# A change to a kernel

A Trainium2 kernel in raw Bass for eight cores. Each change is traced through the code before it is run; then its result is given, and at the end why.

## The inputs

From the reference program:

~~~python
kernel_name = 'mk_seq_postln_d1_jaxref_1024_be1316'
def setup_inputs(seed: int = 0):
    np.random.seed(seed)
    _w = jnp.asarray
    def _L0_attn_setup():
        import jax, jax.numpy as jnp
        import numpy as np
        SEQ_LEN = 2048
        DIM_EMB = 1024
        DIM_K = 1024
        DIM_V = 1024
        BATCH = 4
        key = jax.random.key(seed)
        kx, kq, kk, kv, ko = jax.random.split(key, 5)
        s = DIM_EMB ** (-0.5)
        return {'x': jax.random.normal(kx, (BATCH, SEQ_LEN, DIM_EMB), dtype=jnp.float32), 'Wq': jax.random.normal(kq, (DIM_EMB, DIM_K), dtype=jnp.float32) * s, 'Wk': jax.random.normal(kk, (DIM_EMB, DIM_K), dtype=jnp.float32) * s, 'Wv': jax.random.normal(kv, (DIM_EMB, DIM_V), dtype=jnp.float32) * s, 'Wo': jax.random.normal(ko, (DIM_V, DIM_V), dtype=jnp.float32) * DIM_V ** (-0.5)}
    _L0_attn_in = _L0_attn_setup()
    def _L0_ffn_setup():
        import jax, jax.numpy as jnp
        import numpy as np
        D_MODEL, D_FF, RANK = (1024, 4096, 256)
        B, S = (4, 4096)
        key = jax.random.key(seed)
        ks = jax.random.split(key, 7)
        return {'x': jax.random.normal(ks[0], (B, S, D_MODEL), dtype=jnp.float32), 'U1': jax.random.normal(ks[1], (D_MODEL, RANK), dtype=jnp.float32) * 0.02, 'V1': jax.random.normal(ks[2], (RANK, D_FF), dtype=jnp.float32) * 0.02, 'b1': jnp.zeros((D_FF,), dtype=jnp.float32), 'U2': jax.random.normal(ks[3], (D_FF, RANK), dtype=jnp.float32) * 0.02, 'V2': jax.random.normal(ks[4], (RANK, D_MODEL), dtype=jnp.float32) * 0.02, 'b2': jnp.zeros((D_MODEL,), dtype=jnp.float32)}
    _L0_ffn_in = _L0_ffn_setup()
    _d = {
        "L0_attn_x": _L0_attn_in["x"],
        "L0_attn_Wq": _L0_attn_in["Wq"],
        "L0_attn_Wk": _L0_attn_in["Wk"],
        "L0_attn_Wv": _L0_attn_in["Wv"],
        "L0_attn_Wo": _L0_attn_in["Wo"],
        "L0_ffn_U1": _L0_ffn_in["U1"],
        "L0_ffn_V1": _L0_ffn_in["V1"],
        "L0_ffn_b1": _L0_ffn_in["b1"],
        "L0_ffn_U2": _L0_ffn_in["U2"],
        "L0_ffn_V2": _L0_ffn_in["V2"],
        "L0_ffn_b2": _L0_ffn_in["b2"],
    }
    _x0 = _d["L0_attn_x"]
    _d["L0_attn_x"] = jax.random.normal(jax.random.fold_in(jax.random.key(seed), 1), (4, 8192, 1024), dtype=_x0.dtype)
    del _x0
    return _d
~~~

## The kernel

This version passes the check below. Parts that the changes do not touch are left out, as marked.

~~~python
import numpy as np
import contextlib
import concourse.bass as bass
import concourse.mybir as mybir
from concourse.bass_utils import run_bass_kernel_spmd
F32 = mybir.dt.float32
BF16 = mybir.dt.bfloat16
AF = mybir.ActivationFunctionType
ALU = mybir.AluOpType
AX = mybir.AxisListType
SCALE = 1.0 / 32.0
EPS = 1e-5
NEG = -1.0e30
NG = 8
LAST = NG - 1
# ... lines 16 to 21 stand in the diff
    return 2 * g + 2
def width(g, c, j):
    return 512 if c < 2 * g else 128 * (j + 1)
# ... lines 25 to 31 stand in the diff
    return "turn_dve" if j % 2 == 0 or (c == 0 and ffn_before(g)) else "turn_act"
def final_at(g):
# ... lines 34 to 39 stand in the diff
    ring, ring_out, acc, acc_out, count = {}, [], {}, [], {}
    def put(number, out, key, by):
        count[by] = count.get(by, 0) + 1
        number[key] = len(out)
        out.append((by, count[by]))
# ... lines 45 to 55 left out
    def turned_x(g, c, js=range(4)):
# ... lines 57 to 59 left out
    def turn(g, c, j):
        put(ring, ring_out, ("t", g, c, j), turn_by(g, c, j))
    def hidden(g):
        for rc in range(2):
            put(acc, acc_out, ("q2", g, rc), "q2_act" if rc == 0 else "q2_dve")
        for fc in range(32):
            put(ring, ring_out, ("h", g, fc), "gelu")
    def final(g, js):
        for j in js:
# ... lines 69 to 75 stand in the diff
    product("m", 1, range(6, 8))
    z(0, range(4))
    for f in range(4, 8):
        z(0, [f])
# ... lines 80 to 87 left out
    for g in range(NG):
        nt = chunks(g)
        order = turn_order(g)
# ... lines 91 to 96 left out
        for c in range(nt - 2):
            for j in range(4):
                turn(g, c + 2, j)
            if ffn_before(g):
                final(g - 1, [j for j in range(4) if final_at(g)[j] == c])
        if ffn_before(g):
# ... lines 103 to 132 stand in the diff
for _g in range(NG):
    for _c, _j in turn_order(_g):
        SCALED[(_g, _c, _j)] = len(SCALED) + 1
def stream_numbers():
    number, units = {}, 0
    used = [("full", RING[("s", 1, 3, 3)] + 1)] * 2 + [("acc", ACC[("av", 1, 7)] + 1)] * 3
    for g in range(2, NG):
# ... lines 140 to 143 left out
        order = [(e, u) for u in range(nu) for e in range(2)]
# ... lines 145 to 153 left out
STREAM, USED = stream_numbers()
# ... lines 155 to 168 left out
CAST = {p: ("cast_act", i + 1) for i, p in enumerate(QK[1::2] + X0[1::2])}
CAST.update({p: ("cast_dve", i + 1) for i, p in enumerate(QK[0::2] + X0[0::2])})
CAST.update({p: ("cast_pool", i + 1) for i, p in enumerate(VO + Y)})
def build_program():
    nc = bass.Bass("TRN2", target_bir_lowering=False)
    xt_d = nc.dram_tensor("xt", [16, 128, 4096], F32, kind="ExternalInput")
    xn_d = nc.dram_tensor("xn", [8, 8, 128, 1024], F32, kind="ExternalInput")
    xo_d = nc.dram_tensor("xo", [32, 128, 1024], F32, kind="ExternalInput")
    xg_d = nc.dram_tensor("xg", [8, 128, 1024], F32, kind="ExternalInput")
# ... lines 178 to 180 left out
    wo_d = nc.dram_tensor("wo", [1024, 1024], F32, kind="ExternalInput")
# ... lines 182 to 189 left out
    out_d = nc.dram_tensor("out", [32, 128, 1024], F32, kind="ExternalOutput")
# ... lines 191 to 194 left out
    with ctx:
        E = ctx.enter_context
        P = E(nc.sbuf_tensor("p_sb", [128, 32768], BF16))
        ring = E(nc.sbuf_tensor("x_ring", [128, SLOTS * 4096], BF16))
        wvo = E(nc.sbuf_tensor("wvo", [128, 8192], BF16))
        wf = E(nc.sbuf_tensor("wf", [128, 16384], BF16))
        u1_sb = E(nc.sbuf_tensor("u1_sb", [128, 2048], BF16))
        v2_sb = E(nc.sbuf_tensor("v2_sb", [128, 2048], BF16))
        zt = E(nc.sbuf_tensor("zt", [128, 4096], BF16))
        ot = E(nc.sbuf_tensor("ot", [128, 4096], BF16))
        x1 = E(nc.sbuf_tensor("x1", [128, 4096], F32))
        p1_sb = E(nc.sbuf_tensor("p1_sb", [128, 1024], BF16))
        q2_sb = E(nc.sbuf_tensor("q2_sb", [128, 1024], BF16))
        b2_sb = E(nc.sbuf_tensor("b2_sb", [128, 1024], F32))
        b1_sb = E(nc.sbuf_tensor("b1_sb", [128, 32], F32))
        msk = E(nc.sbuf_tensor("msk", [128, 256], BF16))
        idb = E(nc.sbuf_tensor("idb", [128, 128], BF16))
# ... lines 212 to 218 left out
        recip = E(nc.sbuf_tensor("recip", [128, 4], F32))
# ... lines 220 to 224 left out
        Y0, YR, XT1 = 8192, 16384, 16384
        wqt = P[:, 0:8192]
        wkt = P[:, 8192:16384]
        wvt = P[:, 16384:24576]
# ... lines 229 to 234 stand in the diff
        h_sb = ot
        wf32, ring32, wvo32, P32 = wf.bitcast(F32), ring.bitcast(F32), wvo.bitcast(F32), P.bitcast(F32)
        ot32, u132, v232 = ot.bitcast(F32), u1_sb.bitcast(F32), v2_sb.bitcast(F32)
        const32 = q2_sb.bitcast(F32)
        ps = [E(nc.psum_tensor(f"ps{i}", [128, 512], F32)) for i in range(8)]
        psb = [p.bitcast(BF16) for p in ps]
        S = lambda name: E(nc.semaphore(name))
        s_full, s_acc, s_unit = S("full"), S("acc"), S("unit")
        s_nm, s_nmf, s_fac, s_scaled = S("nm"), S("nmf"), S("fac"), S("scaled")
        s_x16, s_u2 = S("x16"), S("u2")
        s_mv1, s_rs1, s_mv2, s_rs2, s_ln2 = S("mv1"), S("rs1"), S("mv2"), S("rs2"), S("ln2")
        out_of = {n: S("o_" + n) for n in (
# ... lines 247 to 254 left out
        d_out = [S(f"d_out{g}") for g in range(NG)]
# ... lines 256 to 268 left out
        def row(g, j):
            if g == 1:
                return P32[:, XT1 // 2 + j * 1024:XT1 // 2 + (j + 1) * 1024]
            if g == LAST:
                at = slot(STREAM[("v", g, 5, 1) if j < 2 else ("v", g, 6, 0)]) * 2048 + (j % 2) * 1024
                return ring32[:, at:at + 1024]
            return x1[:, j * 1024:(j + 1) * 1024]
        def half(g, j, h):
            return row(g, j)[:, h * 512:(h + 1) * 512]
# ... lines 278 to 298 left out
        def cast_done(eng, piece):
            by, val = CAST[piece]
            eng.wait_ge(cast_by[by], val)
        def halves(a, h):
            return a.rearrange("p (k f) -> p k f", k=2)[:, :, h * 512:(h + 1) * 512]
        def cast_to(piece):
# ... lines 305 to 311 left out
            if what == "o":
                at = h * 4096 + k * 512
# ... lines 314 to 318 left out
        def cast_from(eng, piece):
            what, k, h = piece
            src, sem, val = staged(piece)
# ... lines 322 to 326 left out
            if what == "y" and k >= 4:
                tile_full(eng, ("w", 0, 7))
            return src if h is None else src.rearrange("p (k f) -> p k f", k=2)
        def turned_to(g, c, j, h):
            t, cols, at = (ring, SLOTS * 4096, 0) if g == 0 else (P, 32768, XT1)
            return bass.AP(t, at + c * 4096 + h * 2048 + j * 128, [[cols, 128], [512, 4], [1, 128]])
        def turned_row(j, h):
            return bass.AP(x1t, h * 2048 + j * 128, [[4096, 128], [512, 4], [1, 128]])
        def tile_full(eng, key):
            if key in RING:
                eng.wait_ge(s_full, RING[key] + 1)
                return ps[RING[key] % RB]
            eng.wait_ge(s_acc, ACC[key] + 1)
            return ps[RB + ACC[key] % 2]
        blk = E(nc.Block("main"))
        @blk.gpsimd
        def _(g):
            def cast(p):
                src = cast_from(g, p)
                g.tensor_copy(cast_to(p), src).then_inc(cast_by["cast_pool"], 1)
# ... lines 347 to 358 left out
            def norm2(gi):
                for j in range(4):
                    rstd_of(4 + j, s_mv2, s_rs2, 4 * gi + j + 1)
            g.memset(mhalf[:, :], -0.5)
            g.drain().then_inc(s_const, 1)
# ... lines 364 to 372 left out
            g.dma_start(out=b1_sb[:, :], in_=b1_d.ap()[:, :]).then_inc(d_v1, 16)
            for rc in range(2):
                g.dma_start(out=v2_sb[:, rc * 1024:(rc + 1) * 1024],
                            in_=v2_d.ap()[rc * 128:(rc + 1) * 128, :]).then_inc(d_v2, 16)
            g.dma_start(out=b2_sb[:, :], in_=b2_d.ap()[:, :]).then_inc(d_v2, 16)
# ... lines 378 to 380 left out
            for rc in range(2):
                g.dma_start(out=v1_sb[:, rc * 4096:(rc + 1) * 4096],
                            in_=v1_d.ap()[rc * 128:(rc + 1) * 128, :]).then_inc(d_v1, 16)
# ... lines 384 to 391 left out
            for gi in range(NG):
                norm1(gi)
                if gi + 2 < NG:
                    g.wait_ge(s_full, RING[("s", gi + 1, chunks(gi + 1) - 1, 3)] + 1)
                    if gi > 0:
# ... lines 397 to 410 stand in the diff
                n, off = slot_of(key)
                by, val = USED[n - SLOTS]
                s.wait_ge(used_by[by], val)
                return n, off
# ... lines 415 to 428 left out
            def load_piece(piece):
                what, k, h = piece
                dst, sem, val = staged(piece)
                if what in "xy":
                    i = k if what == "x" else 4 + k
                    src = xo_d.ap()[k if what == "x" else 4 + k] if k < 4 else xg_d.ap()[
# ... lines 435 to 441 left out
                s.dma_start(out=dst, in_=src).then_inc(sem, 16)
# ... lines 443 to 507 left out
        def _(t):
            def claim(key):
                if key in RING:
                    n = RING[key]
                    if n >= RB:
                        by, val = RING_OUT[n - RB]
                        t.wait_ge(out_of[by], val)
                    return n % RB
                n = ACC[key]
                if n >= 2:
                    by, val = ACC_OUT[n - 2]
                    t.wait_ge(out_of[by], val)
                return RB + n % 2
            def bank_of(key):
                return RING[key] % RB if key in RING else RB + ACC[key] % 2
            def emptied(key):
                by, val = RING_OUT[RING[key]] if key in RING else ACC_OUT[ACC[key]]
                t.wait_ge(out_of[by], val)
# ... lines 526 to 604 left out
            def values_chunk(g, e, c, ks=range(4)):
# ... lines 606 to 613 left out
                for k in ks:
                    q0 = 0 if c < 2 * g else k * 128
                    p0 = c * 2048 + k * 512
                    mm = t.matmul(ps[b][:, q0:512], vs[:, off + k * step:off + k * step + 128],
# ... lines 618 to 621 left out
                if c == end:
                    mm.then_inc(s_acc, 1)
                elif c % 8 == 7:
                    mm.then_inc(s_unit, 1)
            def turned_x(g, c, js):
                if g == 0:
                    rows, at = ring, 8192 + c * 4096
                else:
                    rows, at = (ring, YR) if c == 0 else (P, Y0)
                for j in js:
                    cast_done(t, ("xy"[g], 4 * c + j, None))
                    for h in range(2):
                        b = claim(("xp", g, c, j, h))
                        for k in range(4):
                            c0 = at + j * 1024 + (h * 4 + k) * 128
                            mm = t.transpose(psb[b][:, k * 128:(k + 1) * 128],
                                             rows[:, c0:c0 + 128], idb[:, :])
                        mm.then_inc(s_full, 1)
# ... lines 640 to 645 stand in the diff
                                emptied(("av", g, e))
                            mm = t.matmul(ps[b][:, :], ot[:, e * 512 + j * 128:e * 512 + (j + 1) * 128],
# ... lines 648 to 655 stand in the diff
                        for k in range(4):
                            c0 = j * 1024 + (h * 4 + k) * 128
                            mm = t.transpose(psb[b][:, k * 128:(k + 1) * 128],
                                             x16[:, c0:c0 + 128], idb[:, :])
                        mm.then_inc(s_full, 1)
            def narrow(g, rc):
                if rc == 0:
                    if g == 0:
                        t.wait_ge(d_u1, 16 * 8)
                    for j in range(4):
                        for h in range(2):
                            emptied(("xt", g, j, h))
                b = claim(("p1", g, rc))
                for k in range(8):
                    mm = t.matmul(ps[b][:, :], u1_sb[:, k * 256 + rc * 128:k * 256 + (rc + 1) * 128],
                                  x1t[:, k * 512:(k + 1) * 512], start=(k == 0), stop=(k == 7))
                mm.then_inc(s_full, 1)
            def hidden_part(g, fc, rc):
                mm = t.matmul(ps[bank_of(("h", g, fc))][:, :],
                              v1_sb[:, rc * 4096 + fc * 128:rc * 4096 + (fc + 1) * 128],
                              p1_sb[:, rc * 512:(rc + 1) * 512], start=(rc == 0), stop=(rc == 1))
                if rc == 1:
                    mm.then_inc(s_full, 1)
            def down(g, fc):
                emptied(("h", g, fc))
                for rc in range(2):
                    b = claim(("q2", g, rc)) if fc == 0 else bank_of(("q2", g, rc))
                    mm = t.matmul(ps[b][:, :], u2_sb[:, fc * 256 + rc * 128:fc * 256 + (rc + 1) * 128],
                                  h_sb[:, (fc % 8) * 512:(fc % 8 + 1) * 512],
                                  start=(fc == 0), stop=(fc == 31))
                    if fc == 31:
# ... lines 687 to 693 stand in the diff
                    emptied(("p1", g, rc))
                    for fc in range(LAG):
                        if rc == 0:
                            claim(("h", g, fc))
                        hidden_part(g, fc, rc)
                if g == 0:
                    t.wait_ge(d_u2, 16 * 4)
                for fc in range(LAG, 32):
                    claim(("h", g, fc))
                    for rc in range(2):
# ... lines 704 to 710 stand in the diff
                if g == 0 and j == 0:
                    t.wait_ge(d_v2, 16 * 3)
# ... lines 713 to 719 stand in the diff
                                      v2_sb[:, rc * 1024 + h * 512:rc * 1024 + (h + 1) * 512],
                                      start=(rc == 0), stop=(rc == 1))
                    mm.then_inc(s_full, 1)
            def turned(g, c):
                for j in range(4):
# ... lines 725 to 731 stand in the diff
                    for e in range(2):
# ... lines 733 to 751 stand in the diff
                        values_chunk(g, e, c)
            m_by_rows(0, range(8))
            m_by_rows(1, range(4))
            for e in range(4, 6):
# ... lines 756 to 760 left out
            for f in range(8):
                if f % 4 == 0:
                    t.wait_ge(out_of["m_act"], 4 + f)
                    t.wait_ge(out_of["m_dve"], 4 + f)
# ... lines 765 to 780 left out
            for g in range(NG):
                if g > 0:
                    sums(g)
                else:
# ... lines 785 to 790 left out
                    t.wait_ge(out_of["w_act"], 8)
                    t.wait_ge(out_of["w_dve"], 8)
                project(g)
                if g < LAST:
                    if g + 1 == LAST:
# ... lines 796 to 821 stand in the diff
                src = tile_full(sc, key)
                sc.activation(dst, src[:, :], AF.Copy, scale=scale).then_inc(out_of[by], 1)
            def exps(g, ti):
                c = score_chunks(g)[ti]
                for i, j in enumerate(row_order(ti)):
# ... lines 827 to 829 left out
                    sc.wait_ge(s_nm, n)
                    k = j * 16 + ti
                    sc.activation(blocks(c, j, w // 128),
                                  b[:, 0:w].rearrange("p (n k) -> p n k", k=128),
                                  AF.Exp, bias=nm[:, k:k + 1], scale=1.0,
                                  accum_out=rs[:, k:k + 1]).then_inc(out_of["exp"], 1)
                    if ti == chunks(g) - 1:
                        sc.wait_ge(s_nmf, 4 * g + j + 1)
                        sc.activation(fac[:, j * 16:j * 16 + ti + 1], nm[:, j * 16:j * 16 + ti + 1],
                                      AF.Exp, bias=nmf[:, j:j + 1], scale=-1.0).then_inc(s_fac, 1)
# ... lines 840 to 847 left out
            def cast(p):
                src = cast_from(sc, p)
                sc.activation(cast_to(p), src, AF.Copy).then_inc(cast_by["cast_act"], 1)
            def turned_x(g, c, js):
                for j in js:
                    if xp_by(j, 0) == "xp_act":
                        tile_full(sc, ("xp", g, c, j, 0))
                        b = psb[RING[("xp", g, c, j, 0)] % RB]
                        sc.activation(turned_to(g, c, j, 0), b[:, 0:512].rearrange("p (n k) -> p n k", k=128),
                                      AF.Copy).then_inc(out_of["xp_act"], 1)
            def turn_out(g, c, j):
                n = width(g, c, j) // 128
                tile_full(sc, ("t", g, c, j))
# ... lines 861 to 875 stand in the diff
                if g == 0:
                    sc.wait_ge(d_v1, 16 * 3)
                for fc in range(32):
                    b = tile_full(sc, ("h", g, fc))
                    if fc >= 8:
                        sc.wait_ge(s_u2, 31 * g + fc - 7)
                    sc.activation(h_sb[:, (fc % 8) * 512:(fc % 8 + 1) * 512], b[:, :],
                                  AF.Gelu_apprx_tanh, bias=b1_sb[:, fc:fc + 1]
# ... lines 884 to 889 stand in the diff
            m_out(0, (0, 2))
            cast(QK[13])
            m_out(0, (4, 6))
            cast(QK[15])
# ... lines 894 to 914 left out
            for g in range(NG):
                nt = chunks(g)
# ... lines 917 to 926 left out
                if g < LAST:
# ... lines 928 to 931 left out
                    if g + 1 == 4:
                        sc.wait_ge(d_out[1], 64)
                    if g + 1 == 6:
                        sc.wait_ge(d_ms, 16)
# ... lines 936 to 952 stand in the diff
                for e in es:
                    src = tile_full(v, ("m", h, e))
                    v.tensor_scalar(m_sb[:, e * 1024 + h * 512:e * 1024 + (h + 1) * 512],
                                    src[:, :], SCALE, None, ALU.mult).then_inc(out_of["m_dve"], 1)
            def w_out(h, e):
                src = tile_full(v, ("w", h, e))
                v.tensor_copy(wvo[:, e * 1024 + h * 512:e * 1024 + (h + 1) * 512], src[:, :]
                              ).then_inc(out_of["w_dve"], 1)
            def cast(p):
                src = cast_from(v, p)
                v.tensor_copy(cast_to(p), src).then_inc(cast_by["cast_dve"], 1)
            def row_max(g, ti, j):
                c = score_chunks(g)[ti]
                src = tile_full(v, ("s", g, ti, j))
                k = j * 16 + ti
                v.tensor_reduce(nm[:, k:k + 1], src[:, 0:width(g, c, j)], AX.X, ALU.max,
                                negate=True).then_inc(s_nm, 1)
                if ti == chunks(g) - 1:
                    v.drain()
                    v.tensor_reduce(nmf[:, j:j + 1], nm[:, j * 16:j * 16 + ti + 1], AX.X, ALU.min
                                    ).then_inc(s_nmf, 1)
            def rescale(g, c, j):
                ti = score_chunks(g).index(c)
                pv = blocks(c, j, width(g, c, j) // 128)
                v.wait_ge(s_fac, 4 * g + j + 1)
                v.tensor_scalar(pv, pv, fac[:, j * 16 + ti:j * 16 + ti + 1], None, ALU.mult
                                ).then_inc(s_scaled, 1)
            def denominators(g):
                vt = lambda a: bass.AP(a, 0, [[64, 128], [16, 4], [1, chunks(g)]])
                v.tensor_tensor(vt(frs), vt(fac), vt(rs), ALU.mult)
                v.drain()
                v.tensor_reduce(den[:, :], vt(frs), AX.X, ALU.add)
                v.drain()
                v.reciprocal(recip[:, :], den[:, :])
            def turn_out(g, c, j):
                n = width(g, c, j) // 128
                tile_full(v, ("t", g, c, j))
                b = psb[RING[("t", g, c, j)] % RB]
                v.tensor_copy(blocks(c, j, n), b[:, 0:n * 128].rearrange("p (n k) -> p n k", k=128)
                              ).then_inc(out_of["turn_dve"], 1)
            def statistics(g, j, col, s_mv):
                v.drain()
                for h in range(2):
                    v.bn_stats(bst[:, j * 12 + h * 6:j * 12 + (h + 1) * 6], half(g, j, h))
                v.drain()
                v.bn_aggr(mv[:, 2 * col:2 * col + 2], bst[:, j * 12:j * 12 + 12])
                v.drain()
                v.tensor_scalar(vpe[:, col:col + 1], mv[:, 2 * col + 1:2 * col + 2], EPS, None,
                                ALU.add).then_inc(s_mv, 1)
            def norm(dst, g, j, col):
                return v.tensor_scalar(dst, row(g, j), mv[:, 2 * col:2 * col + 1], rstd[:, col:col + 1],
                                       ALU.subtract, ALU.mult)
            def ln1_out(g, j):
                v.wait_ge(s_rs1, 4 * g + j + 1)
                norm(x16[:, j * 1024:(j + 1) * 1024], g, j, j).then_inc(s_x16, 1)
            def residual_piece(g, k):
                if k < 4:
                    norm(row(g, k), g, k, k)
                else:
                    if k == 4:
                        v.drain()
                        if g == 0:
                            v.wait_ge(d_v2, 16 * 3)
                    v.tensor_tensor(row(g, k - 4), row(g, k - 4), b2_sb[:, :], ALU.add)
            def ln2_statistics(g, j):
                statistics(g, j, 4 + j, s_mv2)
            def ln2_out(g, j):
                v.wait_ge(s_rs2, 4 * g + j + 1)
                norm(row(g, j), g, j, 4 + j).then_inc(s_ln2, 1)
            def ln2_pieces(g, ks):
                for k in ks:
                    if k < 4:
                        ln2_statistics(g, k)
                    else:
                        ln2_out(g, k - 4)
            def turned_x(g, c, js):
                for j in js:
                    for h in range(2):
                        if xp_by(j, h) == "xp_dve":
                            tile_full(v, ("xp", g, c, j, h))
                            b = psb[RING[("xp", g, c, j, h)] % RB]
# ... lines 1034 to 1044 stand in the diff
                v.tensor_copy(ot[:, e * 512:(e + 1) * 512], src[:, :]).then_inc(out_of["ot_dve"], 1)
            def narrow_out(g, rc):
                src = tile_full(v, ("p1", g, rc))
                v.tensor_copy(p1_sb[:, rc * 512:(rc + 1) * 512], src[:, :]).then_inc(out_of["p1_dve"], 1)
            def narrow_sums_out(g):
                src = tile_full(v, ("q2", g, 1))
                v.tensor_copy(q2_sb[:, 512:1024], src[:, :]).then_inc(out_of["q2_dve"], 1)
            def final_out(g, j):
                for h in range(2):
# ... lines 1054 to 1059 stand in the diff
            cast(QK[14])
            m_out(0, (5, 7))
            cast(X0[0])
            m_out(1, (1, 3))
            cast(X0[2])
# ... lines 1065 to 1076 left out
            for e in range(8):
                if e % 2 == 1:
                    w_out(0, e)
                if e >= 4:
                    turn_out(0, *turn_order(0)[2 * e - 8])
            for e in range(1, 8, 2):
# ... lines 1083 to 1089 stand in the diff
                    narrow_sums_out(g - 1)
                    for c in range(1, nt):
                        for j in (0, 2):
                            turn_out(g, c, j)
                        for j in range(4):
# ... lines 1095 to 1099 left out
                    sums_out(g, 1)
                    ln2_pieces(g - 1, range(0, 3))
                    sums_out(g, 3)
                    ln2_pieces(g - 1, range(3, 6))
# ... lines 1104 to 1170 stand in the diff
           L0_ffn_U1, L0_ffn_V1, L0_ffn_b1, L0_ffn_U2, L0_ffn_V2, L0_ffn_b2):
    x = np.ascontiguousarray(np.asarray(L0_attn_x, dtype=np.float32))
    B, Sq, D = x.shape
    assert (B, Sq, D) == (4, 8192, 1024)
# ... lines 1175 to 1177 left out
    wo = np.ascontiguousarray(np.asarray(L0_attn_Wo, np.float32))
# ... lines 1179 to 1200 left out
        xt = np.ascontiguousarray(kt.transpose(0, 3, 2, 1)).reshape(16, 128, 4096)
# ... lines 1202 to 1218 left out
~~~

## The check

Each version is built for the chip and then run in the instruction-level simulator with its race detector on. The run must end, and the outputs must be finite and agree with the reference within bounds. A version can fail by a data race, a semaphore race, a deadlock, NaN or inf, wrong values, a read of memory that it has not written, or a refusal by the build. The simulator fills memory that was never written with NaN and refuses most reads of bytes that still belong to an earlier tile. The race detector takes semaphore waits and drains, with what follows from them, as order. Queue order serves between TensorE's matmuls and transposes, except in the row-tile case below; on another engine it does not order a compute instruction's write after an earlier compute instruction's read, whatever the distance. It also counts as data races, when nothing orders them, two engines on one PSUM bank and 32-partition quadrant, reads included; two matmuls from different row tiles of one tiling mode into one bank and quadrant; and two Pool instructions in which different Q7 cores both read or both write the same 16 partitions, the cores being counted from each operand's start partition. A wait on an engine's compute instruction covers its earlier compute instructions. Most reads of SBUF or PSUM bytes last written under another tensor's name are refused, padding included.

## Change 1, to the kernel above

~~~diff
--- before.py
+++ after.py
@@ -16,6 +16,7 @@
 RB = 6
 SLOTS = 5
 LAG = 5
+TURNS_AT, NARROW_AT, FINALS_AT, EMPTY_AT = {2: 11, 3: 14}, 23, {0: 39, 1: 43}, 31 + LAG
 def score_chunks(g):
     return [2 * g, 2 * g + 1] + list(range(2 * g))
 def chunks(g):
@@ -25,7 +26,7 @@
 def row_order(ti):
     return (3, 2, 1, 0) if ti == 0 else (0, 1, 2, 3)
 def ffn_before(g):
-    return 0 < g < LAST
+    return g > 0
 def turn_order(g):
     return [(c, j) for c in range(chunks(g)) for j in range(4)]
 def turn_by(g, c, j):
@@ -34,6 +35,8 @@
     return {0: 0, 1: 1, 2: 2 if g > 1 else "end", 3: "end"}
 def n_units(g):
     return (g + 4) // 4
+def xt_by(g, j, h):
+    return "xt_act" if h == 0 and (g < LAST or j < 2) else "xt_dve"
 def xp_by(j, h):
     return "xp_act" if h == 0 and j < 3 else "xp_dve"
 def psum_numbers():
@@ -69,7 +72,25 @@
             for h in range(2):
                 put(ring, ring_out, ("f", g, j, h), "r2")
     def narrow(g, rc):
-        put(ring, ring_out, ("p1", g, rc), "p1_dve" if g < LAST - 1 else "p1_act")
+        put(ring, ring_out, ("p1", g, rc), "p1_dve")
+    def turn_normed(g, js):
+        for j in js:
+            for h in range(2):
+                put(ring, ring_out, ("xt", g, j, h), xt_by(g, j, h))
+    def last_ffn():
+        for rc in range(2):
+            put(ring, ring_out, ("p1", LAST, rc, 0), "p1_act")
+        for s in range(2):
+            for rc in range(2):
+                put(acc, acc_out, ("q2", LAST, rc, s), "q2_act" if rc == 0 else "q2_dve")
+        for n in range(64):
+            put(ring, ring_out, ("h", LAST, n), "gelu")
+            turn_normed(LAST, [j for j in TURNS_AT if TURNS_AT[j] == n])
+            if n == NARROW_AT:
+                for rc in range(2):
+                    put(ring, ring_out, ("p1", LAST, rc, 1), "p1_dve")
+            final(LAST, [j for j in FINALS_AT if FINALS_AT[j] == n])
+        final(LAST, range(2, 4))
     product("m", 0, range(8), RB)
     product("m", 1, range(6))
     turned_x(0, 0)
@@ -103,30 +124,21 @@
             final(g - 1, [j for j in range(4) if final_at(g)[j] == "end"])
         for j in range(4):
             for h in range(2):
+                if g == LAST and (j, h) == (3, 1):
+                    turn_normed(g, range(2))
                 put(ring, ring_out, ("wo", g, j, h), "x1")
         if g < LAST:
             z(g + 1, range(7))
-        else:
-            hidden(g - 1)
-        for j in range(4):
-            for h in range(2):
-                put(ring, ring_out, ("xt", g, j, h), "xt_act" if h == 0 else "xt_dve")
-        if g < LAST:
+            turn_normed(g, range(4))
             z(g + 1, [7])
             scores(g + 1, range(chunks(g + 1)))
             narrow(g, 0)
             narrow(g, 1)
-            if ffn_before(g + 1):
-                hidden(g)
-                for j in range(4):
-                    turn(g + 1, 0, j)
+            hidden(g)
+            for j in range(4):
+                turn(g + 1, 0, j)
         else:
-            final(g - 1, [0, 1])
-            narrow(g, 0)
-            narrow(g, 1)
-            final(g - 1, [2, 3])
-            hidden(g)
-            final(g, range(4))
+            last_ffn()
     return ring, ring_out, acc, acc_out
 RING, RING_OUT, ACC, ACC_OUT = psum_numbers()
 SCALED = {}
@@ -229,6 +241,7 @@
         wo_sb = P[:, 8192:16384]
         m_sb = P[:, 24576:32768]
         x16 = P[:, 0:4096]
+        h_last = P[:, 4096:8192]
         v1_sb = wf[:, 0:8192]
         u2_sb = wf[:, 8192:16384]
         x1t = ot
@@ -397,14 +410,11 @@
                         cast_xt(2 * gi + 4)
                         cast_xt(2 * gi + 5)
                     cast_xn(gi + 2)
-                if gi == LAST - 1:
-                    continue
-                for n in [gi] if gi < LAST else [LAST - 1, LAST]:
-                    norm2(n)
-                    if n < LAST:
-                        for j in range(4):
-                            g.wait_ge(s_ln2, 4 * n + j + 1)
-                            g.dma_start(out=out_d.ap()[4 * n + j], in_=row(n, j)).then_inc(d_out[n], 16)
+                norm2(gi)
+                if gi < LAST:
+                    for j in range(4):
+                        g.wait_ge(s_ln2, 4 * gi + j + 1)
+                        g.dma_start(out=out_d.ap()[4 * gi + j], in_=row(gi, j)).then_inc(d_out[gi], 16)
         @blk.sync
         def _(s):
             def claim(key):
@@ -640,6 +650,8 @@
             def project(g):
                 for j in range(4):
                     for h in range(2):
+                        if g == LAST and (j, h) == (3, 1):
+                            turn_normed(g, range(2))
                         b = claim(("wo", g, j, h))
                         for e in range(8):
                             if j == 0 and h == 0:
@@ -648,8 +660,8 @@
                                           wvo[:, e * 1024 + h * 512:e * 1024 + (h + 1) * 512],
                                           start=(e == 0), stop=(e == 7))
                         mm.then_inc(s_full, 1)
-            def turn_normed(g):
-                for j in range(4):
+            def turn_normed(g, js):
+                for j in js:
                     t.wait_ge(s_x16, 4 * g + j + 1)
                     for h in range(2):
                         b = claim(("xt", g, j, h))
@@ -687,7 +699,65 @@
                         mm.then_inc(s_acc, 1)
                 if fc < 31:
                     mm.then_inc(s_u2, 1)
-            def ffn(g, turning):
+            def narrow_half(s):
+                for j in (2 * s, 2 * s + 1):
+                    for h in range(2):
+                        emptied(("xt", LAST, j, h))
+                for rc in range(2):
+                    b = claim(("p1", LAST, rc, s))
+                    for k in range(8):
+                        at = k * 512 + s * 256
+                        mm = t.matmul(ps[b][:, 0:256], u1_sb[:, k * 256 + rc * 128:k * 256 + (rc + 1) * 128],
+                                      x1t[:, at:at + 256], start=(k == 0), stop=(k == 7))
+                    mm.then_inc(s_full, 1)
+            def hidden_half(n, rc):
+                s, fc = n // 32, n % 32
+                at = rc * 512 + s * 256
+                mm = t.matmul(ps[bank_of(("h", LAST, n))][:, 0:256],
+                              v1_sb[:, rc * 4096 + fc * 128:rc * 4096 + (fc + 1) * 128],
+                              p1_sb[:, at:at + 256], start=(rc == 0), stop=(rc == 1))
+                if rc == 1:
+                    mm.then_inc(s_full, 1)
+            def down_half(n):
+                s, fc = n // 32, n % 32
+                emptied(("h", LAST, n))
+                for rc in range(2):
+                    b = claim(("q2", LAST, rc, s)) if n == 0 else bank_of(("q2", LAST, rc, s))
+                    mm = t.matmul(ps[b][:, s * 256:(s + 1) * 256],
+                                  u2_sb[:, fc * 256 + rc * 128:fc * 256 + (rc + 1) * 128],
+                                  h_last[:, (n % 8) * 512:(n % 8) * 512 + 256],
+                                  start=(fc == 0), stop=(fc == 31))
+                    if fc == 31:
+                        mm.then_inc(s_acc, 1)
+                if fc < 31:
+                    mm.then_inc(s_u2, 1)
+            def last_ffn():
+                narrow_half(0)
+                for rc in range(2):
+                    emptied(("p1", LAST, rc, 0))
+                    for n in range(LAG):
+                        if rc == 0:
+                            claim(("h", LAST, n))
+                        hidden_half(n, rc)
+                for n in range(LAG, 64):
+                    if n == 32:
+                        for rc in range(2):
+                            emptied(("p1", LAST, rc, 1))
+                    claim(("h", LAST, n))
+                    for rc in range(2):
+                        hidden_half(n, rc)
+                    down_half(n - LAG)
+                    turn_normed(LAST, [j for j in TURNS_AT if TURNS_AT[j] == n])
+                    if n == NARROW_AT:
+                        narrow_half(1)
+                    for j in FINALS_AT:
+                        if FINALS_AT[j] == n:
+                            final(LAST, j)
+                for n in range(64 - LAG, 64):
+                    down_half(n)
+                for j in range(2, 4):
+                    final(LAST, j)
+            def ffn(g):
                 if g == 0:
                     t.wait_ge(d_v1, 16 * 3)
                 for rc in range(2):
@@ -704,7 +774,7 @@
                         hidden_part(g, fc, rc)
                     down(g, fc - LAG)
                 for i in range(LAG):
-                    if turning and i < 4:
+                    if i < 4:
                         turn_tile(g + 1, 0, i)
                     down(g, 32 - LAG + i)
             def final(g, j):
@@ -713,7 +783,9 @@
                 for h in range(2):
                     b = claim(("f", g, j, h))
                     for rc in range(2):
-                        if j == 0 and h == 0:
+                        if g == LAST and j % 2 == 0 and h == 0:
+                            emptied(("q2", g, rc, j // 2))
+                        elif j == 0 and h == 0:
                             emptied(("q2", g, rc))
                         mm = t.matmul(ps[b][:, :],
                                       q2_sb[:, rc * 512 + j * 128:rc * 512 + (j + 1) * 128],
@@ -725,7 +797,7 @@
                     emptied(("t", g, c, j))
             def sums(g):
                 nt = chunks(g)
-                for c, j in turn_order(g)[4:8] if ffn_before(g) else turn_order(g)[0:8]:
+                for c, j in turn_order(g)[4:8]:
                     turn_tile(g, c, j)
                 for c in range(nt - 2):
                     turned(g, c)
@@ -733,19 +805,17 @@
                         for i in range(2):
                             values_chunk(g, e, c, (2 * i, 2 * i + 1))
                             turn_tile(g, c + 2, 2 * e + i)
-                    if ffn_before(g):
-                        for j in range(4):
-                            if final_at(g)[j] == c:
-                                final(g - 1, j)
+                    for j in range(4):
+                        if final_at(g)[j] == c:
+                            final(g - 1, j)
                 turned(g, nt - 2)
                 for e in range(2):
                     values_chunk(g, e, nt - 2)
-                if ffn_before(g) and final_at(g)[2] == "end":
+                if final_at(g)[2] == "end":
                     final(g - 1, 2)
                 turned(g, nt - 1)
                 values_chunk(g, 0, nt - 1)
-                if ffn_before(g):
-                    final(g - 1, 3)
+                final(g - 1, 3)
                 values_chunk(g, 1, nt - 1)
                 for e in range(2, 8):
                     for c in range(nt):
@@ -796,26 +866,15 @@
                         t.wait_ge(d_ml, 16)
                     for f in range(7):
                         z_tile(g + 1, f)
-                    turn_normed(g)
+                    turn_normed(g, range(4))
                     z_tile(g + 1, 7)
                     for ti in range(chunks(g + 1)):
                         score_tiles(g + 1, ti)
                     narrow(g, 0)
                     narrow(g, 1)
-                    if ffn_before(g + 1):
-                        ffn(g, True)
+                    ffn(g)
                 else:
-                    ffn(g - 1, False)
-                    turn_normed(g)
-                    final(g - 1, 0)
-                    final(g - 1, 1)
-                    narrow(g, 0)
-                    narrow(g, 1)
-                    final(g - 1, 2)
-                    final(g - 1, 3)
-                    ffn(g, False)
-                    for j in range(4):
-                        final(g, j)
+                    last_ffn()
         @blk.scalar
         def _(sc):
             def copy_out(key, dst, by, scale=1.0):
@@ -861,15 +920,12 @@
                 b = psb[RING[("t", g, c, j)] % RB]
                 sc.activation(blocks(c, j, n), b[:, 0:n * 128].rearrange("p (n k) -> p n k", k=128),
                               AF.Copy).then_inc(out_of["turn_act"], 1)
-            def normed_out(g):
-                for j in range(4):
+            def normed_out(g, js=range(4)):
+                for j in js:
                     tile_full(sc, ("xt", g, j, 0))
                     b = psb[RING[("xt", g, j, 0)] % RB]
                     sc.activation(turned_row(j, 0), b[:, 0:512].rearrange("p (n k) -> p n k", k=128),
                                   AF.Copy).then_inc(out_of["xt_act"], 1)
-            def narrow_out(g):
-                for rc in range(2):
-                    copy_out(("p1", g, rc), p1_sb[:, rc * 512:(rc + 1) * 512], "p1_act")
             def gelu_early():
                 sc.activation(early[:, :], nc.const_aps.tensor(0.0, (128, 1)), AF.Gelu_apprx_tanh)
             def gelus(g):
@@ -884,6 +940,24 @@
                                   ).then_inc(out_of["gelu"], 1)
             def narrow_sums_out(g):
                 copy_out(("q2", g, 0), q2_sb[:, 0:512], "q2_act")
+            def half_out(key, at, dst, by):
+                src = tile_full(sc, key)
+                sc.activation(dst, src[:, at:at + 256], AF.Copy).then_inc(out_of[by], 1)
+            def last_gelus():
+                for rc in range(2):
+                    half_out(("p1", LAST, rc, 0), 0, p1_sb[:, rc * 512:rc * 512 + 256], "p1_act")
+                for n in range(64):
+                    b = tile_full(sc, ("h", LAST, n))
+                    if n - 8 == 31:
+                        sc.wait_ge(s_acc, ACC[("q2", LAST, 1, 0)] + 1)
+                    elif n >= 8:
+                        sc.wait_ge(s_u2, 31 * LAST + (n - 7 if n - 8 < 31 else n - 8))
+                    sc.activation(h_last[:, (n % 8) * 512:(n % 8) * 512 + 256], b[:, 0:256],
+                                  AF.Gelu_apprx_tanh, bias=b1_sb[:, n % 32:n % 32 + 1]
+                                  ).then_inc(out_of["gelu"], 1)
+                    if n == EMPTY_AT:
+                        half_out(("q2", LAST, 0, 0), 0, q2_sb[:, 0:256], "q2_act")
+                half_out(("q2", LAST, 0, 1), 256, q2_sb[:, 256:512], "q2_act")
             sc.activation(recip[:, 0:1], nc.const_aps.tensor(0.0, (128, 1)), AF.Copy)
             for p in QK[1:12:2]:
                 cast(p)
@@ -936,17 +1010,10 @@
                     for ti in range(chunks(g + 1)):
                         exps(g + 1, ti)
                     gelu_early()
-                    if ffn_before(g + 1):
-                        gelus(g)
-                    else:
-                        narrow_out(g)
+                    gelus(g)
                 else:
-                    gelus(g - 1)
-                    narrow_sums_out(g - 1)
-                    normed_out(g)
-                    narrow_out(g)
-                    gelus(g)
-                    narrow_sums_out(g)
+                    normed_out(g, range(2))
+                    last_gelus()
         @blk.vector
         def _(v):
             def m_out(h, es):
@@ -1034,11 +1101,11 @@
                             v.tensor_copy(turned_to(g, c, j, h),
                                           b[:, 0:512].rearrange("p (n k) -> p n k", k=128)
                                           ).then_inc(out_of["xp_dve"], 1)
-            def normed_out(g):
-                for j in range(4):
-                    tile_full(v, ("xt", g, j, 1))
-                    b = psb[RING[("xt", g, j, 1)] % RB]
-                    v.tensor_copy(turned_row(j, 1), b[:, 0:512].rearrange("p (n k) -> p n k", k=128)
+            def normed_out(g, parts):
+                for j, h in parts:
+                    tile_full(v, ("xt", g, j, h))
+                    b = psb[RING[("xt", g, j, h)] % RB]
+                    v.tensor_copy(turned_row(j, h), b[:, 0:512].rearrange("p (n k) -> p n k", k=128)
                                   ).then_inc(out_of["xt_dve"], 1)
             def sums_out(g, e):
                 src = tile_full(v, ("av", g, e))
@@ -1054,6 +1121,52 @@
                     src = tile_full(v, ("f", g, j, h))
                     v.tensor_tensor(half(g, j, h), src[:, :], half(g, j, h), ALU.add
                                     ).then_inc(out_of["r2"], 1)
+            def projected(g, j):
+                for h in range(2):
+                    src = tile_full(v, ("wo", g, j, h))
+                    v.scalar_tensor_tensor(half(g, j, h), src[:, :], recip[:, j:j + 1], half(g, j, h),
+                                           ALU.mult, ALU.add).then_inc(out_of["x1"], 1)
+            def half_out(key, at, dst, by):
+                src = tile_full(v, key)
+                v.tensor_copy(dst, src[:, at:at + 256]).then_inc(out_of[by], 1)
+            def residual(j0):
+                for j in (j0, j0 + 1):
+                    norm(row(LAST, j), LAST, j, j)
+                v.drain()
+                for j in (j0, j0 + 1):
+                    v.tensor_tensor(row(LAST, j), row(LAST, j), b2_sb[:, :], ALU.add)
+            def last_rows():
+                for j in range(2):
+                    projected(LAST, j)
+                    statistics(LAST, j, j, s_mv1)
+                for j in range(2):
+                    ln1_out(LAST, j)
+                projected(LAST, 2)
+                normed_out(LAST, [(0, 1), (1, 1)])
+                statistics(LAST, 2, 2, s_mv1)
+                projected(LAST, 3)
+                statistics(LAST, 3, 3, s_mv1)
+                for j in range(2, 4):
+                    ln1_out(LAST, j)
+                normed_out(LAST, [(j, h) for j in range(2, 4) for h in range(2)])
+                residual(0)
+                for rc in range(2):
+                    at = rc * 512 + 256
+                    half_out(("p1", LAST, rc, 1), 0, p1_sb[:, at:at + 256], "p1_dve")
+                residual(2)
+                half_out(("q2", LAST, 1, 0), 0, q2_sb[:, 512:768], "q2_dve")
+                for j in range(2):
+                    final_out(LAST, j)
+                for j in range(2):
+                    ln2_statistics(LAST, j)
+                for j in range(2):
+                    ln2_out(LAST, j)
+                half_out(("q2", LAST, 1, 1), 256, q2_sb[:, 768:1024], "q2_dve")
+                for j in range(2, 4):
+                    final_out(LAST, j)
+                    ln2_statistics(LAST, j)
+                for j in range(2, 4):
+                    ln2_out(LAST, j)
             for p in QK[0:13:2]:
                 cast(p)
             m_out(0, (1, 3))
@@ -1083,7 +1196,6 @@
                 w_out(1, e)
             for g in range(NG):
                 nt = chunks(g)
-                order = turn_order(g)
                 if ffn_before(g):
                     for j in range(4):
                         turn_out(g, 0, j)
@@ -1104,67 +1216,38 @@
                     sums_out(g, 5)
                     ln2_pieces(g - 1, range(6, 8))
                     sums_out(g, 7)
-                elif g == 0:
+                else:
                     for e in range(8):
                         if e % 2 == 1:
                             sums_out(0, e)
                         turned_x(1, e // 4, [e % 4])
-                else:
-                    for i, (c, j) in enumerate(order):
-                        if i + 8 < len(order):
-                            rescale(g, *order[i + 8])
-                        if j % 2 == 0:
-                            turn_out(g, c, j)
-                    denominators(g)
-                    for e in range(1, 8, 2):
-                        sums_out(g, e)
                 if g == 0:
                     for j in range(4):
                         v.wait_ge(d_x0[j], 16)
                 else:
                     v.wait_ge(d_xo[g], 64)
+                if g == LAST:
+                    last_rows()
+                    continue
                 for j in range(4):
-                    for h in range(2):
-                        src = tile_full(v, ("wo", g, j, h))
-                        v.scalar_tensor_tensor(half(g, j, h), src[:, :], recip[:, j:j + 1], half(g, j, h),
-                                               ALU.mult, ALU.add).then_inc(out_of["x1"], 1)
+                    projected(g, j)
                     statistics(g, j, j, s_mv1)
                     if j > 0:
                         ln1_out(g, j - 1)
                 ln1_out(g, 3)
-                if g < LAST:
-                    normed_out(g)
-                    nt = chunks(g + 1)
-                    pieces = list(range(8))
-                    for ti in range(nt):
-                        for j in row_order(ti):
-                            row_max(g + 1, ti, j)
-                            if pieces and ti >= (1 if g == 0 else 2):
-                                residual_piece(g, pieces.pop(0))
-                    if ffn_before(g + 1):
-                        narrow_out(g, 0)
-                        narrow_out(g, 1)
-                        for c, j in turn_order(g + 1):
-                            rescale(g + 1, c, j)
-                        denominators(g + 1)
-                    else:
-                        for c, j in turn_order(g + 1)[:8]:
-                            rescale(g + 1, c, j)
-                else:
-                    for k in range(8):
-                        residual_piece(g, k)
-                    narrow_sums_out(g - 1)
-                    normed_out(g)
-                    for j in range(4):
-                        final_out(g - 1, j)
-                    ln2_pieces(g - 1, range(8))
-                    narrow_sums_out(g)
-                    for j in range(4):
-                        final_out(g, j)
-                        ln2_statistics(g, j)
-                        if j > 0:
-                            ln2_out(g, j - 1)
-                    ln2_out(g, 3)
+                normed_out(g, [(j, 1) for j in range(4)])
+                nt = chunks(g + 1)
+                pieces = list(range(8))
+                for ti in range(nt):
+                    for j in row_order(ti):
+                        row_max(g + 1, ti, j)
+                        if pieces and ti >= (1 if g == 0 else 2):
+                            residual_piece(g, pieces.pop(0))
+                narrow_out(g, 0)
+                narrow_out(g, 1)
+                for c, j in turn_order(g + 1):
+                    rescale(g + 1, c, j)
+                denominators(g + 1)
     return nc
 _NC_CACHE = {}
 def kernel(L0_attn_x, L0_attn_Wq, L0_attn_Wk, L0_attn_Wv, L0_attn_Wo,
~~~

### Trace

1. Hunks in order.
   - Constants TURNS_AT, NARROW_AT, FINALS_AT and EMPTY_AT (=36) are added.
   - `ffn_before` becomes true for g=7, and `xt_by` is added.
   - `psum_numbers` gains `turn_normed` and `last_ffn` (ring and acc numbering), with two `xt` rows numbered before `wo(7,3,1)`.
   - `h_last = P[:, 4096:8192]` is added.
   - Pool: `norm2(gi)` and the stores now run every round.
   - TensorE: `project`, `turn_normed`, `narrow_half`, `hidden_half`, `down_half`, `last_ffn`, `ffn`, `final` and `sums` change.
   - ScalarE: `normed_out`, `half_out` and `last_gelus`.
   - VectorE: `normed_out(parts)`, `projected`, `residual`, `last_rows`, and the main loop without its LAST branch.

2. Ring numbering around the last projection. Counting from wo(0,0)=0: wo(3,0)=6, xt(0,0)..xt(1,1)=7..10, wo(3,1)=11, p1=12,13, h0=14. The claim of 10 waits for 4 (wo(2,0)) and 11 for 5 (wo(2,1)). VectorE runs `projected(LAST, 2)` before `normed_out(LAST, [(0, 1), (1, 1)])`, so both come free. The transposes wait for s_x16 29 and 30, and `ln1_out` 0 and 1 precede `projected(LAST, 2)`. Is there a cycle? No: wo(3,1) is needed only by `projected(LAST, 3)`, after those copies.

3. `ot` doubles as `x1t`. `turned_row(j, h)` writes columns k*512+j*128, which are the columns that `project` reads for row tile j only. Rows 0 and 1 are written after their `xt` tile is full, hence after project 0..2; the pending wo(3,1) reads the j=3 columns. Rows 2 and 3 are written at n=11 and n=14, after all of `project`. Disjoint or ordered.

4. `h_last` and `x16` lie over probability chunks 0..3 of g=7. The first gelu waits for an h tile and the first `ln1_out` follows a full `wo` tile; both follow every `values_chunk` matmul on TensorE's queue. The matmuls themselves waited for the turn copies. Bytes are written before `down_half` reads them, through `emptied(("h", LAST, n))`.

5. VectorE order in `last_rows`. Does `residual(0)` overwrite rows 0 and 1 after unordered reads by `ln1_out`? `statistics(LAST, 2, ...)` starts with `v.drain()` between them. For rows 2 and 3, the drain inside `residual(0)` follows their `ln1_out`. `final_out(0)` reads rows added in `residual(0)`; the drain in `residual(2)` comes between. `final_out(2)` follows the drains of `ln2_statistics`. All ordered.

6. Pool: norm1(6), norm2(6), stores of 6, norm1(7), norm2(7). VectorE finishes ln2 of 6 in the sums phase of g=7, before `last_rows`, so norm1(7) is not held up for ever. The hidden lines of the ScalarE g loop cannot be checked here.

7. Gelu slot reuse. n=8 waits s_u2 ≥ 217+1 (down 0). n=38 waits 217+31 (down 30). n=39 waits for the accumulator of down 31. n=40 waits 217+32, since down 31 gives no s_u2 and down 32 is the 32nd. The counts agree.

8. Ring in the last FFN: h11=25, xt(2)=26,27, h12=28, xt(3)=31,32, h23=41, p1 half 1=42,43, h39=59, f(0)=60,61, h40=62. Claim 42 waits for 36 (h18), whose gelu needs down 10, already issued. Claim 62 waits for 56 (h36), whose gelu needs down 28. TensorE's order matches the `put` order, so no cycle appears.

9. Accumulators. `last_ffn` numbers q2 as (rc0,s0), (rc1,s0), (rc0,s1), (rc1,s1): N, N+1, N+2, N+3. `bank_of` gives `RB + ACC[key] % 2`, so s1 of each rc is in the same bank as s0. `down_half` writes columns `s * 256:(s + 1) * 256`: s0 in 0:256, s1 in 256:512 of that bank, all 128 partitions.

10. Which wait separates the s1 writes from the reads of s0? The line is `b = claim(("q2", LAST, rc, s)) if n == 0 else bank_of(("q2", LAST, rc, s))`. At n=0 both s0 tiles are claimed. At n=32, where s becomes 1 and fc is 0, the test fails and `bank_of` waits for nothing. Tile N+2 is therefore never claimed, and ACC_OUT[N] is not awaited there.

11. Other waits ahead of `down_half(32)`, which runs at loop n=37: `claim(("h", LAST, 37))` at ring 57 waits for 51 (h31); `emptied(("h", LAST, 32))` waits for gelu 32. ScalarE's `half_out(("q2", LAST, 0, 0), 0, ...)` stands after gelu 36, later than both. VectorE's `half_out(("q2", LAST, 1, 0), ...)` starts once s_acc is high enough and after `residual(2)`; its increment q2_dve is awaited by TensorE first in `final(LAST, 0)` at n=39. So downs 32, 33 and 34 are issued into both banks with no order against the two reads.

12. Do disjoint columns save it? The Trainium skill's PSUM page states that two engines on one bank and 32-partition quadrant collide even at disjoint columns, and the check counts this as a race. The data of s0 would survive `start` at fc=0, since only bits are cleared, so the values are not the first issue. The reads also cannot precede down 31: they wait on s_acc, so they can fall beside downs 32 to 34.

13. Weighing: turning rows early, `h_last`, VectorE reuse and the slot counts close. The unordered pair in the q2 banks exists on every schedule: TensorE writes of half 1 against ScalarE and VectorE reads of half 0. The forecast is a PSUM bank conflict reported as a data race.

Verdict before the run: it fails with a data race (chance of passing: 4 in 100).

### Result

The version failed with a data race.

~~~text
PsumBankConflict: PSUM bank conflict (core 0): Activation READ(ps6) and the earlier PE WRITE(ps6) both use PSUM bank 6, partitions 0-31, and nothing orders them: the earlier instruction is PE instruction #8693 and engine Activation is only synchronized with PE instructions through #8681.
Prior Instruction I-12847 :  PE Matmult out=[dt.float32@ps6_set+256:[[512, 128], [1, 256]]] in=[dt.bfloat16@p_sb_set+5120:[[32768, 128], [1, 256]], dt.bfloat16@wf_set+8704:[[16384, 128], [1, 128]]] start_tensor_calc=False stop_tensor_calc=False tile_size=(128, 128) tile_position=(0, 0) 
Current Instruction I-15023 : ACT Activation out=[dt.bfloat16@q2_sb_set:[[1024, 128], [1, 256]]] in=[dt.float32@ps6_set:[[512, 128], [1, 256]], 0, 1, 0] func=ActivationFunctionType.Copy  update:S[o_q2_act]++1
~~~

## Trying a fix

Step 10 found it. The earlier PE WRITE to ps6+256 is down 34 (`h_last` column 5120, `u2_sb` offset 512, rc 0); the Activation READ of ps6 is the half-0 `half_out`. Half 1 must claim its tiles at `fc == 0`, awaiting both reads.

~~~diff
--- before.py
+++ after.py
@@ -723,5 +723,5 @@
                 emptied(("h", LAST, n))
                 for rc in range(2):
-                    b = claim(("q2", LAST, rc, s)) if n == 0 else bank_of(("q2", LAST, rc, s))
+                    b = claim(("q2", LAST, rc, s)) if fc == 0 else bank_of(("q2", LAST, rc, s))
                     mm = t.matmul(ps[b][:, s * 256:(s + 1) * 256],
                                   u2_sb[:, fc * 256 + rc * 128:fc * 256 + (rc + 1) * 128],
~~~

At n=32 the claims of N+2 and N+3 wait for ACC_OUT[N] and ACC_OUT[N+1], the `q2_act` and `q2_dve` reads of half 0. The new risk is a deadlock, but those reads need only gelu 36, the second `p1` half and down 31, all fed before down 32. No count changes. A second fault hidden behind this report, in the late `final` or row work, remains the larger doubt. Chance of passing: 88 in 100.

The patched version passed the check.

The patched version passes, so the report on ps6 is gone and no deadlock came with the new claims; it was not run on a chip. The patch cures the fault. Column 5120 in the message is a column of `p_sb`; in `h_last` it is column 1024, which is slot 2 and so fits down 34. The patch gives up the overlap of the half-0 reads with downs 32 to 34. "Half 1 must claim its tiles at `fc == 0`" is too strong: `emptied(("q2", LAST, rc, 0))` for both rc before `down_half(32)` would give the same order.

## Why change 1 failed

The rule comes from the check and from the Trainium skill's PSUM page: two engines on one bank and quadrant collide at disjoint columns too. Before the change, `down` claimed each q2 tile at `fc == 0`, so the first write into a bank waited for the read of the tile before it there.

The fault could show on a chip: the same page gives measurements of `PSUM_COLLISION` and wrong reads for such overlaps. The failing version was not run on one.

The trace in hindsight. Steps 9 to 12 decided it: a shared bank, a claim only at n=0, and reads that wait only for half 0 to be complete. The message shows ScalarE's read; VectorE's pair in the other bank is not named, but it follows from the printed lines, and the patched line orders both.

Step 11's count of three unordered downs holds, since `final(LAST, 0)` stands after `down_half(34)` at n=39.

One phrase of step 1 is false: Pool's stores shown there run only for `gi < LAST`, not every round. The verdict does not rest on it. Step 6 rested partly on left-out lines. The patched version keeps the early transposes, `h_last` and the gelu counts, and its pass supports steps 2 to 8 on those points.

To carry over. When an accumulation is split into halves whose tile numbers share a bank by modulo, check that the first matmul of every half claims its tile or waits in another way for the reads of the tile before it in that bank, and treat unordered accesses by two engines to one bank and quadrant as a conflict even at disjoint columns.
